# A change to a kernel

A Trainium2 kernel in Tile for eight cores. Each change is traced through the code before it is run; then its result is given, and at the end why.

## The inputs

From the reference program:

~~~python
kernel_name = 'mk_seq_preln_d1_jaxref_r8_dd3721'
_drawn_inputs = setup_float32
def setup_float32(seed: int=0):
    np.random.seed(seed)
    _w = jnp.asarray
    def _L0_attn_setup():
        import jax, jax.numpy as jnp
        import numpy as np
        B, L, D_IN, D_OUT, H, WIN = (1, 256, 128, 128, 16, 64)
        D_H = D_OUT // H
        key = jax.random.key(0)
        ks = jax.random.split(key, 5)
        s = 0.02
        return {'x': jax.random.normal(ks[0], (B, L, D_IN), dtype=jnp.float32), 'Wq': jax.random.normal(ks[1], (D_IN, D_OUT), dtype=jnp.float32) * s, 'Wk': jax.random.normal(ks[2], (D_IN, D_OUT), dtype=jnp.float32) * s, 'Wv': jax.random.normal(ks[3], (D_IN, D_OUT), dtype=jnp.float32) * s, 'Wo': jax.random.normal(ks[4], (D_OUT, D_IN), dtype=jnp.float32) * s}
    _L0_attn_in = _L0_attn_setup()
    def _L0_ffn_setup():
        import jax, jax.numpy as jnp
        import numpy as np
        TOP_K = 2
        CAPACITY_FACTOR = 1.0
        key = jax.random.key(0)
        ks = jax.random.split(key, 4)
        sl, bs, hs, ffn, E = (256, 8, 128, 512, 8)
        x = jax.random.normal(ks[0], (sl, bs, hs), dtype=jnp.float32)
        w_router = jax.random.normal(ks[1], (hs, E), dtype=jnp.float32) * 0.02
        w1 = jax.random.normal(ks[2], (E, hs, ffn), dtype=jnp.float32) * 0.02
        w2 = jax.random.normal(ks[3], (E, ffn, hs), dtype=jnp.float32) * 0.02
        bias = jnp.zeros((1, 1, hs), dtype=jnp.float32)
        return {'x': x, 'w_router': w_router, 'w1': w1, 'w2': w2, 'bias': bias}
    _L0_ffn_in = _L0_ffn_setup()
    _d = {'L0_attn_x': _L0_attn_in['x'], 'L0_attn_Wq': _L0_attn_in['Wq'], 'L0_attn_Wk': _L0_attn_in['Wk'], 'L0_attn_Wv': _L0_attn_in['Wv'], 'L0_attn_Wo': _L0_attn_in['Wo'], 'L0_ffn_w_router': _L0_ffn_in['w_router'], 'L0_ffn_w1': _L0_ffn_in['w1'], 'L0_ffn_w2': _L0_ffn_in['w2'], 'L0_ffn_bias': _L0_ffn_in['bias']}
    _x0 = _d['L0_attn_x']
    _d['L0_attn_x'] = jax.random.normal(jax.random.fold_in(jax.random.key(0), 1), (8, 1024, 128), dtype=_x0.dtype)
    del _x0
    return _d
def setup_float32(seed=0):
    import zlib
    import numpy as np
    out = dict(_drawn_inputs(seed))
    spreads = {'L0_ffn_bias': (0.0, 0.1)}
    factors = {'L0_attn_Wq': 8.0,
     'L0_attn_Wk': 8.0,
     'L0_attn_Wv': 8.0,
     'L0_attn_Wo': 7.971,
     'L0_ffn_w_router': 5.303,
     'L0_ffn_w1': 4.756,
     'L0_ffn_w2': 4.689}
    for name, (base, spread) in spreads.items():
        noise = np.random.default_rng([zlib.crc32(name.encode()), seed]).standard_normal(out[name].shape)
        drawn = base * np.exp(spread * noise) if base else spread * noise
        out[name] = jnp.asarray(drawn.astype(out[name].dtype))
    for name, factor in factors.items():
        out[name] = (out[name] * factor).astype(out[name].dtype)
    return out
def setup_inputs():
    return {k: jnp.asarray(v).astype(jnp.bfloat16) for k, v in setup_float32(0).items()}
~~~

## The kernel

This version passes the check below.

~~~python
import ml_dtypes
import numpy as np
import concourse.bass as bass
from concourse import mybir
F32 = mybir.dt.float32
BF16 = mybir.dt.bfloat16
F16 = mybir.dt.float16
ALU = mybir.AluOpType
AF = mybir.ActivationFunctionType
AX = mybir.AxisListType
CORES = ("core_a", "core_b", "hbm")
SSCALE = 2.0**-16
def input_shard_spec():
    return {"L0_attn_x": (CORES, None, None)}
def _consts():
    p = np.arange(128)
    s = p // 32
    i = p % 32
    ident = np.eye(128)
    selT = (i[:, None] == i[None, :]).astype(np.float32)
    c = np.arange(96)
    age = c[None, :] - i[:, None]
    tri = np.where((age >= 0) & (age < 64), 0.0, -30000.0)
    tri4 = np.tile(tri, (1, 4))
    hm = np.repeat(((p // 8) % 4)[:, None] == np.arange(4)[None, :], 32, axis=1)
    vm = np.repeat(s[:, None] == np.arange(4)[None, :], 8, axis=1)
    ca = np.concatenate([ident, selT, tri4, hm, vm], 1).astype(np.float16)
    iota = np.tile((1000 + np.arange(64))[None, :], (128, 1))
    lstrict = (p[:, None] < p[None, :]).astype(np.float32)
    cb = np.concatenate([lstrict, iota], 1).astype(np.float16)
    tb = np.tile(-1e-6 * np.arange(8), (128, 2))
    cf = tb.astype(np.float32)
    sones = (((np.arange(32) // 8)[None, :] == s[:, None]) * SSCALE).astype(ml_dtypes.bfloat16)
    lt = np.repeat((np.arange(8)[None, :] < np.arange(8)[:, None]), 8, axis=1)
    return ca, cb, cf, sones, lt.astype(np.float32)
def kernel(tc, ins, outs):
    nc = tc.nc
    x, out = ins["L0_attn_x"], outs[0]
    pid = nc.sync.partition_id()
    ca_d, cb_d, cf_d, so_d, lt_d = [nc.inline_tensor(a, name=f"cst{k}") for k, a in enumerate(_consts())]
    Q = range(4)
    with (
        tc.tile_pool(name="w", bufs=1) as wp,
        tc.tile_pool(name="act", bufs=1) as ap,
        tc.tile_pool(name="tmp", bufs=2) as tp,
        tc.tile_pool(name="psb", bufs=2, space=bass.MemoryType.PSUM) as pb,
        tc.tile_pool(name="psa", bufs=2, space=bass.MemoryType.PSUM) as pa,
        tc.tile_pool(name="pss", bufs=2, space=bass.MemoryType.PSUM) as pss,
    ):
        big = lambda: pb.tile([128, 2, 512], F32, name="big")
        accb = lambda: pa.tile([128, 512], F32, name="accb")
        sm = lambda: pss.tile([128, 512], F32, name="sm")
        sm16 = lambda: pss.tile([128, 1024], F16, name="sm16", tag="sm")
        xv = x[0].rearrange("(q p c) d -> p q c d", q=4, c=2)
        xs = [ap.tile([128, 2, 128], BF16, name=f"xs{q}") for q in Q]
        ca = wp.tile([128, 800], F16, name="ca")
        cf = wp.tile([128, 16], F32, name="cf")
        cb = wp.tile([128, 192], F16, name="cb")
        sones = wp.tile([128, 32], BF16, name="sones")
        wqkv = [wp.tile([128, 128], BF16, name=f"wqkv{k}") for k in range(4)]
        wr = wp.tile([128, 8], BF16, name="wr")
        bias = wp.tile([128, 128], BF16, name="bias")
        lt = wp.tile([128, 64], F32, name="lt")
        w1 = wp.tile([128, 8, 512], BF16, name="w1")
        w2 = wp.tile([128, 8, 4, 128], BF16, name="w2")
        nc.sync.dma_start(out=xs[0][:], in_=xv[:, 0])
        nc.scalar.dma_start(out=ca[:, 0:128], in_=ca_d[:, 0:128])
        nc.sync.dma_start(out=xs[1][:], in_=xv[:, 1])
        nc.scalar.dma_start(out=wqkv[0][:], in_=ins["L0_attn_Wq"][:, :])
        nc.sync.dma_start(out=wqkv[1][:], in_=ins["L0_attn_Wk"][:, :])
        nc.scalar.preload_act_table_set("natural_log_exp_and_others")
        nc.sync.dma_start(out=wqkv[2][:], in_=ins["L0_attn_Wv"][:, :])
        nc.sync.dma_start(out=ca[:, 128:800], in_=ca_d[:, 128:800])
        nc.sync.dma_start(out=xs[2][:], in_=xv[:, 2])
        nc.sync.dma_start(out=xs[3][:], in_=xv[:, 3])
        nc.sync.dma_start(out=sones[:], in_=so_d[:, :])
        nc.sync.dma_start(out=wqkv[3][:], in_=ins["L0_attn_Wo"][:, :])
        nc.sync.dma_start(out=wr[:], in_=ins["L0_ffn_w_router"][:, :])
        nc.sync.dma_start(out=cf[:], in_=cf_d[:, :])
        nc.sync.dma_start(out=cb[:], in_=cb_d[:, :])
        nc.sync.dma_start(out=bias[:], in_=ins["L0_ffn_bias"][0].broadcast_to([128, 128]))
        nc.sync.dma_start(out=lt[:], in_=lt_d[bass.ds(pid, 1), :].broadcast_to([128, 64]))
        for e2 in range(2):
            es = slice(4 * e2, 4 * e2 + 4)
            nc.sync.dma_start(out=w1[:, es], in_=ins["L0_ffn_w1"][es].rearrange("e h f -> h e f"))
        for e2 in range(2):
            es = slice(4 * e2, 4 * e2 + 4)
            nc.sync.dma_start(out=w2[:, es], in_=ins["L0_ffn_w2"][es].rearrange("e (f c) h -> f e c h", c=4))
        ident, selT, tri4 = ca[:, 0:128], ca[:, 128:256], ca[:, 256:640]
        hm = ca[:, 640:768].rearrange("p (s i) -> p s i", s=4)
        vm = ca[:, 768:800].rearrange("p (s d) -> p s d", s=4)
        lstrict, iota = cb[:, 0:128], cb[:, 128:192]
        ones = wp.tile([128, 128], F16, name="ones")
        mhalf = wp.tile([128, 2], F32, name="mhalf")
        nc.gpsimd.memset(mhalf[:], -0.5)
        eps = wp.tile([128, 1], F32, name="eps")
        nc.vector.memset(eps[:], 1e-5)
        nc.vector.memset(ones[:], 1.0)
        def bn(src):
            st = tp.tile([128, 2, 6], F32, name="st", bufs=4)
            mv = tp.tile([128, 2, 2], F32, name="mv", bufs=8)
            for c in range(2):
                nc.vector.bn_stats(out=st[:, c], in_=src[:, c])
            for c in range(2):
                nc.vector.bn_aggr(out=mv[:, c], in_=st[:, c])
            return mv
        def rstd_act(mv):
            r = tp.tile([128, 2], F32, name="rstd", bufs=8)
            nc.scalar.activation(r[:], mv[:, :, 1], AF.Ln, bias=eps[:])
            nc.scalar.activation(r[:], r[:], AF.Exp, scale=-0.5)
            return r
        def rstd_pool(mv):
            r = tp.tile([128, 2], F32, name="rstd", bufs=8)
            nc.gpsimd.tensor_scalar(out=r[:], in0=mv[:, :, 1], scalar1=1e-5, scalar2=None, op0=ALU.add)
            nc.gpsimd.tensor_tensor(out=r[:], in0=r[:], in1=mhalf[:], op=ALU.pow)
            return r
        def normalize(src, dst, mv, r):
            for c in range(2):
                nc.vector.tensor_scalar(
                    out=dst[:, c], in0=src[:, c], scalar1=mv[:, c, 0:1], scalar2=r[:, c : c + 1],
                    op0=ALU.subtract, op1=ALU.mult,
                )
        qT = [ap.tile([128, 320], F16, name=f"qT{q}") for q in Q]
        kx = [ap.tile([128, 8, 4, 32], F16, name=f"kx{q}") for q in Q]
        vx = [ap.tile([128, 8, 4, 4, 8], F16, name=f"vx{q}") for q in Q]
        kT = [ap.tile([128, 256], F16, name=f"kT{q}") for q in Q]
        vc = [ap.tile([128, 8, 4, 8], F16, name=f"vc{q}") for q in Q]
        xnT = [ap.tile([128, 256], F16, name=f"xnT{q}") for q in Q]
        nc.gpsimd.memset(qT[3][:, 256:320], 0.0)
        S = {}
        zr = wp.tile([128, 512], F16, name="zr")
        nc.vector.memset(zr[:], 0.0)
        wu = big()
        for k in range(7):
            nc.tensor.matmul(wu[:, 0], zr[:, 0:128], zr[:], start=True, stop=True)
        def h_bn(q):
            S["mv", q] = bn(xs[q])
        def h_rs(q):
            S["r", q] = rstd_act(S["mv", q])
        def h_norm(q):
            xn = tp.tile([128, 2, 128], F16, name="xn", bufs=3)
            normalize(xs[q], xn, S["mv", q], S["r", q])
            S["xn", q] = xn
        def h_T(q):
            ps = sm16()
            for c in range(2):
                nc.tensor.transpose(ps[:, c * 128 : (c + 1) * 128], S["xn", q][:, c], ident)
            S["hps", q] = ps
        def h_xt(q):
            nc.vector.tensor_copy(
                out=xnT[q][:].rearrange("p (t c) -> p c t", c=2),
                in_=S["hps", q][:, 0:256].rearrange("p (c t) -> p c t", c=2),
            )
        def h_qk(q):
            ps = sm()
            S["qk", q] = ps
            nc.tensor.matmul(ps[:, 0:256], wqkv[0][:], xnT[q][:], start=True, stop=True)
            nc.tensor.matmul(ps[:, 256:512], wqkv[1][:], xnT[q][:], start=True, stop=True)
        def h_cp(q):
            ps = S["qk", q]
            nc.scalar.copy(kT[q][:], ps[:, 256:512])
            nc.scalar.copy(qT[q][:, 0:256], ps[:, 0:256])
            if q:
                nc.gpsimd.tensor_copy(out=qT[q - 1][:, 256:320], in_=qT[q][:, 0:64])
        def h_kx(q, lo=0, n=8):
            sh = [128, n, 4, 32]
            nc.vector.tensor_tensor(
                out=kx[q][:, lo : lo + n],
                in0=kT[q][:].rearrange("p (b i) -> p b i", i=32)[:, lo : lo + n].unsqueeze(2).broadcast_to(sh),
                in1=hm.unsqueeze(1).broadcast_to(sh), op=ALU.mult,
            )
        def h_v(q):
            ps = sm()
            for b in range(8):
                for s in range(4):
                    nc.tensor.matmul(
                        ps[32 * s : 32 * s + 32, 32 * b : 32 * b + 32], xnT[q][:, 32 * b : 32 * b + 32],
                        wqkv[2][:].rearrange("p (g s d) -> p g s d", g=4, s=4)[:, :, s], start=True, stop=True,
                    )
            S["v", q] = ps
        def h_vc(q, dve=False):
            ps = S["v", q]
            if dve:
                nc.vector.tensor_copy(out=vc[q][:].rearrange("p b g d -> p (b g d)"), in_=ps[:, 0:256])
            else:
                nc.scalar.copy(vc[q][:].rearrange("p b g d -> p (b g d)"), ps[:, 0:256])
        def h_vx(q):
            sh = [128, 32, 4, 8]
            nc.vector.tensor_tensor(
                out=vx[q][:].rearrange("p b g s d -> p (b g) s d"),
                in0=vc[q][:].rearrange("p b g d -> p (b g) d").unsqueeze(2).broadcast_to(sh),
                in1=vm.unsqueeze(1).broadcast_to(sh), op=ALU.mult,
            )
        acc = [None] * 4
        first = [0] * 4
        tri2 = tri4.rearrange("p (j k c) -> p j k c", j=4, k=3)[:, :, 0:3:2]
        quads = [slice(32 * g, 32 * g + 32) for g in range(4)]
        def sc(G, gp):
            q, u = divmod(G, 2)
            ps = big()
            S["sc", G, gp] = ps
            for gg in range(2):
                r = quads[2 * gp + gg]
                nc.tensor.matmul(
                    ps[:, gg, 0:384].rearrange("p (j k c) -> p j k c", j=4, k=3)[:, :, 0:3:2],
                    selT[r], tri2[r], start=True, stop=False, skip_group_check=True,
                )
            for j in range(4):
                b = 4 * u + j
                for gg in range(2):
                    r = quads[2 * gp + gg]
                    nc.tensor.matmul(
                        ps[:, gg, j * 96 : (j + 1) * 96], kx[q][r, b].rearrange("p s i -> p (s i)"),
                        qT[q][r, b * 32 : b * 32 + 96], start=False, stop=True, skip_group_check=True,
                    )
        def ex_(G, gp):
            P = tp.tile([128, 2, 384], BF16, name="P", bufs=6)
            nc.scalar.activation(P[:], S["sc", G, gp][:, :, 0:384], AF.Exp, scale=8.0**-0.5)
            S["P", G, gp] = P
        def pv(G):
            q, u = divmod(G, 2)
            Ps = [S["P", G, 0], S["P", G, 1]]
            if G == 0:
                acc[0] = accb()
            if u == 1 and q < 3:
                acc[q + 1] = accb()
            for j in range(4):
                b = 4 * u + j
                gb = 8 * q + b
                for qq in (q, q + 1):
                    lo, hi = max(32 * gb, 256 * qq), min(32 * gb + 96, 256 * qq + 256)
                    if lo >= hi or qq > 3:
                        continue
                    for k in range(2):
                        for g in range(4):
                            lhsT = vx[q][:, b, g].rearrange("p s d -> p (s d)") if k == 0 else sones[:]
                            oo = k * 256 - 256 * qq
                            nc.tensor.matmul(
                                acc[qq][quads[g], lo + oo : hi + oo], lhsT,
                                Ps[g // 2][:, g % 2, j * 96 + lo - 32 * gb : j * 96 + hi - 32 * gb],
                                start=(first[qq] < 4), stop=False, skip_group_check=True,
                            )
                            first[qq] += 1
        def warm(q, n):
            for k in range(n):
                nc.tensor.matmul(acc[q][:], zr[:, 0:128], zr[:], start=False, stop=False, skip_group_check=True)
        x2 = [ap.tile([128, 2, 128], F32, name=f"x2{q}") for q in Q]
        xf = [ap.tile([128, 2, 128], F16, name=f"xf{q}") for q in Q]
        sel = ap.tile([128, 4, 2, 8], F16, name="sel")
        lg = ap.tile([128, 4, 2, 8], F32, name="lg")
        m8 = ap.tile([128, 4, 2, 8], F32, name="m8")
        OH = [ap.tile([128, 2, 8, 64], F16, name=f"OH{q}") for q in Q]
        def p_ls(q):
            ls = tp.tile([128, 256], F32, name="ls")
            S["ls", q] = ls
            nc.scalar.activation(ls[:], acc[q][:, 256:512], AF.Ln)
            nc.scalar.activation(ls[:], ls[:], AF.Exp, scale=-1.0)
        def p_ctx(q):
            ls = S["ls", q]
            ctx = ap.tile([128, 256], F16, name=f"ctx{q}")
            nc.vector.scalar_tensor_tensor(
                out=ctx[:], in0=acc[q][:, 0:256], scalar=SSCALE, in1=ls[:], op0=ALU.mult, op1=ALU.mult
            )
            S["ctx", q] = ctx
        def p_wo(q):
            ps = sm()
            S["pps", q] = ps
            for c in range(2):
                nc.tensor.matmul(
                    ps[:, c * 128 : c * 128 + 128], S["ctx", q][:].rearrange("p (t c) -> p c t", c=2)[:, c], wqkv[3][:],
                    start=True, stop=True,
                )
        def p_res(q):
            ps = S["pps", q]
            nc.vector.tensor_tensor(
                out=x2[q][:], in0=ps[:, 0:256].rearrange("p (c d) -> p c d", c=2), in1=xs[q][:], op=ALU.add
            )
            S["mv2", q] = bn(x2[q])
            S["r2", q] = rstd_pool(S["mv2", q])
        def p_norm(q):
            normalize(x2[q], xf[q], S["mv2", q], S["r2", q])
            nc.gpsimd.tensor_tensor(
                out=x2[q][:], in0=x2[q][:], in1=bias[:].unsqueeze(1).broadcast_to([128, 2, 128]), op=ALU.add
            )
        def p_T(q):
            xt_ps = S["pps", q][:, 256:384].bitcast(F16)
            for c in range(2):
                nc.tensor.transpose(xt_ps[:, c * 128 : (c + 1) * 128], xf[q][:, c], ident)
        def p_xf(q):
            ps = S["pps", q]
            xfT = tp.tile([128, 256], F16, name="xfT")
            S["xfT", q] = xfT
            nc.vector.tensor_copy(out=xfT[:], in_=ps[:, 256:384].bitcast(F16))
        def p_lg(q):
            ps = S["pps", q]
            xfT = S["xfT", q]
            for c in range(2):
                nc.tensor.matmul(
                    ps[:, 384 + c * 8 : 392 + c * 8], xfT[:, c * 128 : (c + 1) * 128], wr[:], start=True, stop=True
                )
        def p_rt(q):
            ps = S["pps", q]
            nc.vector.tensor_tensor(
                out=lg[:, q], in0=ps[:, 384:400].rearrange("p (c e) -> p c e", c=2),
                in1=cf[:].rearrange("p (c e) -> p c e", c=2), op=ALU.add,
            )
            for c in range(2):
                nc.vector.max(out=m8[:, q, c], in_=lg[:, q, c])
            nc.vector.tensor_tensor(
                out=sel[:, q], in0=lg[:, q], in1=m8[:, q, :, 1:2].broadcast_to([128, 2, 8]), op=ALU.is_ge
            )
        def p_rk(q):
            ps = S["pps", q]
            nc.tensor.matmul(
                ps[:, 448:464], lstrict, sel[:, q].rearrange("p c e -> p (c e)"), start=True, stop=True
            )
        def p_qv(q):
            ps = S["pps", q]
            qv = tp.tile([128, 16, 2], F16, name="qv", bufs=4)
            S["qv", q] = qv
            nc.vector.scalar_tensor_tensor(
                out=qv[:], in0=sel[:, q].rearrange("p c e -> p (c e)").unsqueeze(2).broadcast_to([128, 16, 2]), scalar=1000.0, in1=ps[:, 448:464].unsqueeze(2).broadcast_to([128, 16, 2]),
                op0=ALU.mult, op1=ALU.add,
            )
        def p_oh(q, eng=None):
            qv = S["qv", q]
            (eng or nc.vector).tensor_tensor(
                out=OH[q][:].rearrange("p c e (j k) -> p (c e) j k", k=2), in0=qv[:].unsqueeze(2).broadcast_to([128, 16, 32, 2]),
                in1=iota.rearrange("p (j k) -> p j k", k=2).unsqueeze(1).broadcast_to([128, 16, 32, 2]), op=ALU.is_equal,
            )
        W16 = ap.tile([128, 64, 2], F16, name="W16")
        ct = ap.tile([128, 8], F32, name="ct")
        cts = ap.tile([128, 8, 8], F32, name="cts")
        rks = ap.tile([128, 64], F32, name="rks")
        ex = ap.tile([128, 8, 8], F32, name="rex")
        def r_cnt():
            cps = sm()
            S["cps"] = cps
            nc.tensor.matmul(cps[:, 0:64], ones[:], sel[:].rearrange("p q c e -> p (q c e)"), start=True, stop=True)
        def r_send(cc, recv):
            cps = S["cps"]
            nc.vector.tensor_reduce(
                out=ct[:], in_=cps[:, 0:64].rearrange("p (a e) -> p e a", e=8), axis=AX.X, op=ALU.add
            )
            S["inc"] = cc.remote_dma_broadcast_einops(cts[:], ct[:], remote_sem=recv, repeat="R p f -> S p R f")
        def r_rank():
            sh = [128, 4, 2, 8]
            rps = sm()
            rv = rps[:, 0:64].rearrange("p (q c e) -> p q c e", q=4, c=2)
            for c in range(2):
                nc.tensor.matmul(
                    rv, lstrict, sel[:, :, c : c + 1].broadcast_to(sh), start=(c == 0), stop=False, skip_group_check=True
                )
            nc.tensor.matmul(rv[:, :, 1], ident, sel[:, :, 0], start=False, stop=False, skip_group_check=True)
            for q in range(3):
                for c in range(2):
                    nc.tensor.matmul(
                        rps[:, 16 * (q + 1) : 64], ones[:],
                        sel[:, q, c : c + 1].broadcast_to([128, 2 * (3 - q), 8]),
                        start=False, stop=False, skip_group_check=True,
                    )
            nc.vector.tensor_copy(out=rks[:], in_=rps[:, 0:64])
        def r_soft():
            l3 = lg[:].rearrange("p q c e -> p (q c) e")
            m3 = m8[:].rearrange("p q c e -> p (q c) e")
            d = tp.tile([128, 8, 8], F32, name="rd")
            nc.vector.tensor_tensor(out=d[:], in0=l3, in1=m3[:, :, 0:1].broadcast_to([128, 8, 8]), op=ALU.subtract)
            t = tp.tile([128, 8, 8], F32, name="rt")
            tanh = nc.scalar.activation(t[:], d[:], AF.Tanh, scale=0.5)
            nc.vector.tensor_scalar(out=d[:], in0=t[:], scalar1=-1.0, scalar2=1.0, op0=ALU.mult, op1=ALU.add)
            nc.vector.reciprocal(out=d[:], in_=d[:])
            nc.vector.scalar_tensor_tensor(out=ex[:], in0=t[:], scalar=1.0, in1=d[:], op0=ALU.add, op1=ALU.mult)
            se = tp.tile([128, 8], F32, name="se")
            nc.vector.tensor_reduce(out=se[:], in_=ex[:], axis=AX.X, op=ALU.add)
            nc.vector.reciprocal(out=se[:], in_=se[:])
            s3 = sel[:].rearrange("p q c e -> p (q c) e")
            nc.vector.tensor_tensor(out=ex[:], in0=ex[:], in1=se[:].unsqueeze(2).broadcast_to([128, 8, 8]), op=ALU.mult)
            nc.vector.tensor_tensor(out=ex[:], in0=ex[:], in1=s3, op=ALU.mult)
        def r_valid(cc, recv):
            cc.wait_inc(recv, S["inc"], acquire=[cts[:]])
            cm = tp.tile([128, 8, 8], F32, name="cm")
            nc.vector.tensor_tensor(out=cm[:], in0=cts[:], in1=lt[:].rearrange("p (a b) -> p a b", a=8), op=ALU.mult)
            base = tp.tile([128, 8], F32, name="base")
            nc.vector.tensor_reduce(out=base[:], in_=cm[:].rearrange("p r e -> p e r"), axis=AX.X, op=ALU.add)
            rk = tp.tile([128, 8, 8], F32, name="rk")
            nc.vector.tensor_tensor(
                out=rk[:], in0=rks[:].rearrange("p (a e) -> p a e", e=8),
                in1=base[:].unsqueeze(1).broadcast_to([128, 8, 8]), op=ALU.add,
            )
            nc.vector.scalar_tensor_tensor(
                out=W16[:], in0=rk[:].rearrange("p a e -> p (a e)").unsqueeze(2).broadcast_to([128, 64, 2]), scalar=2047.5,
                in1=ex[:].rearrange("p a e -> p (a e)").unsqueeze(2).broadcast_to([128, 64, 2]), op0=ALU.is_lt, op1=ALU.mult,
            )
        mine = [ap.tile([128, 256], BF16, name=f"mine{q}") for q in Q]
        every = [ap.tile([128, 8, 256], BF16, name=f"every{q}") for q in Q]
        def f_gather(q):
            xg = tp.tile([128, 8, 2, 64], F16, name="xg")
            S["xg", q] = xg
            ps = big()
            S["gps", q] = ps
            for c in range(2):
                nc.tensor.matmul(
                    ps[:, c], xf[q][:, c], OH[q][:, c].rearrange("p e j -> p (e j)"), start=True, stop=True
                )
        def f_xg(q):
            ps, xg = S["gps", q], S["xg", q]
            nc.scalar.copy(xg[:].rearrange("p e c j -> p c e j"), ps[:].rearrange("p c (e j) -> p c e j", e=8))
        def f_up(q, e2):
            ps = big()
            for ee in range(2):
                e = 2 * e2 + ee
                for f in range(4):
                    nc.tensor.matmul(
                        ps[:, ee, f * 128 : f * 128 + 128], w1[:, e].rearrange("p (f c) -> p c f", c=4)[:, f],
                        S["xg", q][:, e].rearrange("p c j -> p (c j)"), start=True, stop=True,
                    )
            h = tp.tile([128, 2, 4, 128], BF16, name="hT", bufs=12)
            nc.scalar.activation(h[:].rearrange("p a f s -> p a (f s)"), ps[:], AF.Gelu_apprx_tanh)
            S["h", q, e2] = h
        def f_ow(q):
            ow = tp.tile([128, 2, 8, 64], F16, name="ow")
            S["ow", q] = ow
            nc.vector.tensor_tensor(
                out=ow[:].rearrange("p c e (j k) -> p (c e) j k", k=2),
                in0=OH[q][:].rearrange("p c e (j k) -> p (c e) j k", k=2),
                in1=W16[:, 16 * q : 16 * q + 16].unsqueeze(2).broadcast_to([128, 16, 32, 2]), op=ALU.mult,
            )
        def f_oht(q):
            tps = sm16()
            S["tps", q] = tps
            for e in range(8):
                for c in range(2):
                    nc.tensor.transpose(
                        tps[64 * c : 64 * c + 64, 128 * e : 128 * e + 128], S["ow", q][:, c, e], ident
                    )
        def f_ohc(q):
            OHT = tp.tile([128, 8, 128], F16, name="OHT")
            nc.vector.tensor_copy(out=OHT[:].rearrange("p e t -> p (e t)"), in_=S["tps", q][:])
            S["OHT", q] = OHT
        def f_down(q, e2):
            if e2 % 2 == 0:
                S["y", q, e2 // 2] = accb()
            yv = S["y", q, e2 // 2][:].rearrange("p (e d) -> p e d", e=4)
            for ee in range(2):
                e = 2 * e2 + ee
                for f in range(4):
                    nc.tensor.matmul(
                        yv[:, e % 4], S["h", q, e2][:, ee, f], w2[:, e, f], start=(f == 0), stop=(f == 3)
                    )
        def f_ys(q, e4):
            if e4 == 0:
                S["ys", q] = tp.tile([128, 8, 128], F16, name="ys", bufs=3)
            nc.vector.tensor_copy(
                out=S["ys", q][:, 4 * e4 : 4 * e4 + 4], in_=S["y", q, e4][:].rearrange("p (e d) -> p e d", e=4)
            )
        def f_comb(q):
            ops = big()
            S["ops", q] = ops
            for e in range(8):
                for c in range(2):
                    nc.tensor.matmul(
                        ops[:, c, 0:128], S["OHT", q][64 * c : 64 * c + 64, e], S["ys", q][64 * c : 64 * c + 64, e],
                        start=(e == 0), stop=(e == 7),
                    )
        def f_out(q):
            ops = S["ops", q]
            nc.vector.tensor_tensor(
                out=mine[q][:].rearrange("p (c d) -> p c d", c=2), in0=ops[:, :, 0:128], in1=x2[q][:], op=ALU.add
            )
        def ship(q, cc, sem):
            inc = cc.remote_dma_broadcast_einops(every[q][:], mine[q][:], remote_sem=sem, repeat="R p f -> S p R f")
            cc.wait_inc(sem, inc, acquire=[every[q][:]])
            nc.sync.dma_start(
                out=out[:, 256 * q : 256 * q + 256, :].rearrange("r (p c) d -> p r (c d)", c=2), in_=every[q][:]
            )
        ET = mybir.EngineType
        with tc.collective(
            replica_groups=[list(range(8))], shared_outs=[cts[:]] + [e[:] for e in every], sems=5
        ) as cc, tc.manual_schedule(engines={ET.PE, ET.Activation, ET.DVE}):
            h_bn(0)
            h_bn(1)
            h_rs(0)
            h_rs(1)
            h_norm(0)
            h_T(0)
            h_xt(0)
            h_qk(0)
            h_norm(1)
            h_T(1)
            h_v(0)
            h_cp(0)
            h_vc(0)
            h_xt(1)
            h_qk(1)
            h_kx(0, 0, 4)
            h_cp(1)
            sc(0, 0)
            sc(0, 1)
            ex_(0, 0)
            h_kx(0, 4, 4)
            h_bn(2)
            h_bn(3)
            h_v(1)
            ex_(0, 1)
            h_vx(0)
            h_kx(1)
            h_rs(2)
            h_rs(3)
            h_vc(1)
            sc(1, 0)
            sc(1, 1)
            ex_(1, 0)
            ex_(1, 1)
            h_norm(2)
            h_T(2)
            h_norm(3)
            pv(0)
            h_xt(2)
            h_vx(1)
            h_T(3)
            sc(2, 0)
            h_qk(2)
            h_cp(2)
            sc(2, 1)
            ex_(2, 0)
            ex_(2, 1)
            h_xt(3)
            h_kx(2)
            pv(1)
            h_qk(3)
            h_v(2)
            sc(3, 0)
            warm(1, 1)
            sc(3, 1)
            h_cp(3)
            h_vc(2, True)
            ex_(3, 0)
            ex_(3, 1)
            h_vx(2)
            h_kx(3)
            pv(2)
            h_v(3)
            h_vc(3, True)
            sc(4, 0)
            p_ls(0)
            p_ctx(0)
            ex_(4, 0)
            sc(4, 1)
            ex_(4, 1)
            h_vx(3)
            pv(3)
            p_wo(0)
            p_res(0)
            sc(5, 0)
            warm(2, 1)
            p_ls(1)
            p_ctx(1)
            ex_(5, 0)
            sc(5, 1)
            ex_(5, 1)
            pv(4)
            p_wo(1)
            p_norm(0)
            p_T(0)
            p_xf(0)
            p_res(1)
            sc(6, 0)
            p_lg(0)
            p_rt(0)
            sc(6, 1)
            ex_(6, 0)
            ex_(6, 1)
            pv(5)
            p_rk(0)
            p_norm(1)
            p_qv(0)
            sc(7, 0)
            p_T(1)
            p_ls(2)
            p_oh(0)
            p_ctx(2)
            ex_(7, 0)
            sc(7, 1)
            ex_(7, 1)
            p_wo(2)
            pv(6)
            p_xf(1)
            p_res(2)
            p_lg(1)
            p_rt(1)
            f_gather(0)
            f_xg(0)
            pv(7)
            p_rk(1)
            p_ls(3)
            nc.scalar.preload_act_table_set("gelu_apprx_tanh_and_others")
            p_norm(2)
            p_ctx(3)
            p_qv(1)
            f_up(0, 0)
            p_T(2)
            p_wo(3)
            p_oh(1)
            p_xf(2)
            p_res(3)
            p_lg(2)
            f_gather(1)
            p_rt(2)
            p_rk(2)
            f_xg(1)
            f_up(0, 1)
            p_norm(3)
            p_T(3)
            p_qv(2)
            f_down(0, 0)
            p_xf(3)
            p_lg(3)
            f_up(0, 2)
            p_rt(3)
            f_down(0, 1)
            r_cnt()
            p_rk(3)
            r_send(cc, cc.sems[0])
            p_qv(3)
            f_ys(0, 0)
            f_up(0, 3)
            f_down(0, 2)
            p_oh(2)
            f_up(1, 0)
            f_down(0, 3)
            r_rank()
            f_ys(0, 1)
            r_soft()
            f_up(1, 1)
            f_down(1, 0)
            f_gather(2)
            f_xg(2)
            f_up(1, 2)
            f_down(1, 1)
            f_ys(1, 0)
            p_oh(3)
            f_up(1, 3)
            f_down(1, 2)
            f_up(2, 0)
            f_down(1, 3)
            r_valid(cc, cc.sems[0])
            f_ow(0)
            f_ys(1, 1)
            f_up(2, 1)
            f_oht(0)
            f_ohc(0)
            f_down(2, 0)
            f_gather(3)
            f_xg(3)
            f_up(2, 2)
            f_ow(1)
            f_comb(0)
            f_out(0)
            ship(0, cc, cc.sems[1])
            f_down(2, 1)
            f_ys(2, 0)
            f_oht(1)
            f_up(2, 3)
            f_ohc(1)
            f_down(2, 2)
            f_ow(2)
            f_up(3, 0)
            f_comb(1)
            f_out(1)
            ship(1, cc, cc.sems[2])
            f_down(2, 3)
            f_ys(2, 1)
            f_ow(3)
            f_up(3, 1)
            f_oht(2)
            f_ohc(2)
            f_down(3, 0)
            f_up(3, 2)
            f_comb(2)
            f_out(2)
            ship(2, cc, cc.sems[3])
            f_down(3, 1)
            f_ys(3, 0)
            f_oht(3)
            f_ohc(3)
            f_up(3, 3)
            f_down(3, 2)
            f_down(3, 3)
            f_ys(3, 1)
            f_comb(3)
            f_out(3)
            ship(3, cc, cc.sems[4])
~~~

## The check

Each version is built for the chip and then run in the instruction-level simulator with its race detector on. The run must end, and the outputs must be finite and agree with the reference within bounds. A version can fail by a data race, a semaphore race, a deadlock, NaN or inf, wrong values, a read of memory that it has not written, or a refusal by the build. The simulator fills memory that was never written with NaN and refuses most reads of bytes that still belong to an earlier tile. Tile gives a tile its slot at its first write; tiles of one tag take their slots in the order in which the code first writes them, while other ready work may be reordered; a deadlock over slots is found when the kernel is built. The race detector takes semaphore waits and drains, with what follows from them, as order. Queue order serves between TensorE's matmuls and transposes, except in the row-tile case below; on another engine it does not order a compute instruction's write after an earlier compute instruction's read, whatever the distance. It also counts as data races, when nothing orders them, two engines on one PSUM bank and 32-partition quadrant, reads included; two matmuls from different row tiles of one tiling mode into one bank and quadrant; and two Pool instructions in which different Q7 cores both read or both write the same 16 partitions, the cores being counted from each operand's start partition. A wait on an engine's compute instruction covers its earlier compute instructions. Most reads of SBUF or PSUM bytes last written under another tensor's name are refused, padding included.

## Change 1, to the kernel above

~~~diff
--- before.py
+++ after.py
@@ -25,7 +25,7 @@
     hm = np.repeat(((p // 8) % 4)[:, None] == np.arange(4)[None, :], 32, axis=1)
     vm = np.repeat(s[:, None] == np.arange(4)[None, :], 8, axis=1)
     ca = np.concatenate([ident, selT, tri4, hm, vm], 1).astype(np.float16)
-    iota = np.tile((1000 + np.arange(64))[None, :], (128, 1))
+    iota = np.tile((1000 + np.arange(128))[None, :], (128, 1))
     lstrict = (p[:, None] < p[None, :]).astype(np.float32)
     cb = np.concatenate([lstrict, iota], 1).astype(np.float16)
     tb = np.tile(-1e-6 * np.arange(8), (128, 2))
@@ -39,6 +39,7 @@
     pid = nc.sync.partition_id()
     ca_d, cb_d, cf_d, so_d, lt_d = [nc.inline_tensor(a, name=f"cst{k}") for k, a in enumerate(_consts())]
     Q = range(4)
+    ET = mybir.EngineType
     with (
         tc.tile_pool(name="w", bufs=1) as wp,
         tc.tile_pool(name="act", bufs=1) as ap,
@@ -55,7 +56,7 @@
         xs = [ap.tile([128, 2, 128], BF16, name=f"xs{q}") for q in Q]
         ca = wp.tile([128, 800], F16, name="ca")
         cf = wp.tile([128, 16], F32, name="cf")
-        cb = wp.tile([128, 192], F16, name="cb")
+        cb = wp.tile([128, 256], F16, name="cb")
         sones = wp.tile([128, 32], BF16, name="sones")
         wqkv = [wp.tile([128, 128], BF16, name=f"wqkv{k}") for k in range(4)]
         wr = wp.tile([128, 8], BF16, name="wr")
@@ -89,7 +90,7 @@
         ident, selT, tri4 = ca[:, 0:128], ca[:, 128:256], ca[:, 256:640]
         hm = ca[:, 640:768].rearrange("p (s i) -> p s i", s=4)
         vm = ca[:, 768:800].rearrange("p (s d) -> p s d", s=4)
-        lstrict, iota = cb[:, 0:128], cb[:, 128:192]
+        lstrict, iota = cb[:, 0:128], [cb[:, 128:192], cb[:, 192:256]]
         ones = wp.tile([128, 128], F16, name="ones")
         mhalf = wp.tile([128, 2], F32, name="mhalf")
         nc.gpsimd.memset(mhalf[:], -0.5)
@@ -250,6 +251,8 @@
         lg = ap.tile([128, 4, 2, 8], F32, name="lg")
         m8 = ap.tile([128, 4, 2, 8], F32, name="m8")
         OH = [ap.tile([128, 2, 8, 64], F16, name=f"OH{q}") for q in Q]
+        OH = OH + [ap.tile([128, 2, 8, 64], F16, name="OHx")] * 4
+        xf = xf + xf
         def p_ls(q):
             ls = tp.tile([128, 256], F32, name="ls")
             S["ls", q] = ls
@@ -323,13 +326,14 @@
                 op0=ALU.mult, op1=ALU.add,
             )
         def p_oh(q, eng=None):
-            qv = S["qv", q]
+            qv = S["qv", q % 4]
             (eng or nc.vector).tensor_tensor(
                 out=OH[q][:].rearrange("p c e (j k) -> p (c e) j k", k=2), in0=qv[:].unsqueeze(2).broadcast_to([128, 16, 32, 2]),
-                in1=iota.rearrange("p (j k) -> p j k", k=2).unsqueeze(1).broadcast_to([128, 16, 32, 2]), op=ALU.is_equal,
+                in1=iota[q // 4].rearrange("p (j k) -> p j k", k=2).unsqueeze(1).broadcast_to([128, 16, 32, 2]), op=ALU.is_equal,
             )
         W16 = ap.tile([128, 64, 2], F16, name="W16")
         ct = ap.tile([128, 8], F32, name="ct")
+        ovf = ap.tile([128, 1], mybir.dt.int32, name="ovf")
         cts = ap.tile([128, 8, 8], F32, name="cts")
         rks = ap.tile([128, 64], F32, name="rks")
         ex = ap.tile([128, 8, 8], F32, name="rex")
@@ -343,6 +347,25 @@
                 out=ct[:], in_=cps[:, 0:64].rearrange("p (a e) -> p e a", e=8), axis=AX.X, op=ALU.add
             )
             S["inc"] = cc.remote_dma_broadcast_einops(cts[:], ct[:], remote_sem=recv, repeat="R p f -> S p R f")
+        def r_flag():
+            nc.vector.tensor_reduce(out=ovf[:], in_=S["cps"][:, 0:64], axis=AX.X, op=ALU.max)
+        def r_over():
+            rv = nc.values_load(ovf[0:1, 0:1], engines=(ET.PE, ET.Activation, ET.DVE), min_val=0, max_val=128)
+            with tc.If(rv > 64):
+                for q in range(4, 8):
+                    p_oh(q)
+                    f_gather(q)
+                    f_xg(q)
+                    f_ow(q)
+                    f_oht(q)
+                    f_ohc(q)
+                    for e2 in range(4):
+                        f_up(q, e2)
+                        f_down(q, e2)
+                        if e2 % 2:
+                            f_ys(q, e2 // 2)
+                    f_comb(q)
+                    f_out(q)
         def r_rank():
             sh = [128, 4, 2, 8]
             rps = sm()
@@ -423,7 +446,7 @@
             nc.vector.tensor_tensor(
                 out=ow[:].rearrange("p c e (j k) -> p (c e) j k", k=2),
                 in0=OH[q][:].rearrange("p c e (j k) -> p (c e) j k", k=2),
-                in1=W16[:, 16 * q : 16 * q + 16].unsqueeze(2).broadcast_to([128, 16, 32, 2]), op=ALU.mult,
+                in1=W16[:, 16 * (q % 4) : 16 * (q % 4) + 16].unsqueeze(2).broadcast_to([128, 16, 32, 2]), op=ALU.mult,
             )
         def f_oht(q):
             tps = sm16()
@@ -464,6 +487,9 @@
                     )
         def f_out(q):
             ops = S["ops", q]
+            if q >= 4:
+                nc.vector.tensor_tensor(out=x2[q - 4][:], in0=ops[:, :, 0:128], in1=x2[q - 4][:], op=ALU.add)
+                return
             nc.vector.tensor_tensor(
                 out=mine[q][:].rearrange("p (c d) -> p c d", c=2), in0=ops[:, :, 0:128], in1=x2[q][:], op=ALU.add
             )
@@ -473,7 +499,6 @@
             nc.sync.dma_start(
                 out=out[:, 256 * q : 256 * q + 256, :].rearrange("r (p c) d -> p r (c d)", c=2), in_=every[q][:]
             )
-        ET = mybir.EngineType
         with tc.collective(
             replica_groups=[list(range(8))], shared_outs=[cts[:]] + [e[:] for e in every], sems=5
         ) as cc, tc.manual_schedule(engines={ET.PE, ET.Activation, ET.DVE}):
@@ -621,6 +646,7 @@
             r_cnt()
             p_rk(3)
             r_send(cc, cc.sems[0])
+            r_flag()
             p_qv(3)
             f_ys(0, 0)
             f_up(0, 3)
@@ -644,6 +670,7 @@
             f_up(2, 0)
             f_down(1, 3)
             r_valid(cc, cc.sems[0])
+            r_over()
             f_ow(0)
             f_ys(1, 1)
             f_up(2, 1)
~~~

### Trace

1. The diff, hunk by hunk.
   - `iota` constant grows from 64 to 128 columns, values 1000..1127, so `cb` is [128,256] F16.
   - `ET` is defined earlier; its later definition goes.
   - `cb` tile becomes 256 wide; `iota` becomes a list of two 64-column views.
   - `OH` gains four entries that are one tile `OHx`; `xf` is doubled by reference.
   - `p_oh` reads `S["qv", q % 4]` and `iota[q // 4]`.
   - New int32 tile `ovf` [128,1].
   - `r_flag` reduces the `cps` bank to `ovf`; `r_over` loads it into registers and runs passes q=4..7 under `tc.If(rv > 64)`.
   - `f_ow` indexes `W16` with `q % 4`; `f_out` adds into `x2[q-4]` for q>=4.
   - Calls: `r_flag()` after `r_send`, `r_over()` after `r_valid`.

2. Constants. `np.concatenate([lstrict, iota], 1)` gives 128+128 = 256 columns, and `cb[:]` is 256 wide, so `nc.sync.dma_start(out=cb[:], in_=cb_d[:, :])` matches. 1127 is below 2048, so fp16 holds each value exactly. `iota[0]` is columns 128..191, the old values; `iota[1]` is 192..255, values 1064..1127. The only reader of `iota` is `p_oh`, which now indexes the list with 0 for q<4 and 1 for q in 4..7.

3. Does the second one-hot select the right tokens? `qv` is 1000*sel + rank. A selected token of rank 64..127 has 1064..1127 and meets exactly one column of `iota[1]`; an unselected one has at most 127 and meets none. The two passes are disjoint, and `xf[q]` for q=4 is `xf[0]`.

4. Lifetime of `qv`. `bufs=4`, and just four tiles are made, q=0..3. Their last reads move into the block; no fifth tile asks for a slot. Closed by `name="qv", bufs=4`.

5. `r_flag`. `ovf` is written by VectorE from `cps[:, 0:64]`, PSUM fp32. `cps` was filled by `r_cnt` across all 64 columns and all partitions (ones is 128 wide). Max along the free axis is a legal VectorE reduction, and counts up to 128 convert to int32 exactly. Does it clash with PE in that bank? Between `r_cnt` and `r_flag` PE runs `p_rk(3)`, which writes `pps` of q=3, another tile and so another bank. The next sm tile is `rps` in `r_rank`; by then `p_qv(3)` has finished with `pps(3)`, and either slot it takes carries Tile's wait for its readers, `r_flag` included.

6. `r_over`'s load. `values_load(ovf[0:1, 0:1], engines=(PE, Activation, DVE), ...)` reads one int32 that `r_flag` wrote whole, under the same name. The cross-engine waits are Tile's. The engines inside the block: `p_oh`, `f_ow`, `f_ohc`, `f_ys`, `f_out` on VectorE; `f_gather`, `f_up`, `f_oht`, `f_down`, `f_comb` on TensorE; `f_xg` and the Gelu on ScalarE. None uses GpSimd or a DMA, so the three registers cover every engine that branches. No remote send sits in the block, so cores taking different branches leave the collective counts alone.

7. Slots at entry, as the block is a unit placed before `f_ow(0)` and `f_ys(1, 1)`.
   - accb, 2 slots: `y(1,1)` was written by `f_down(1, 2)` and `f_down(1, 3)`, and its reader `f_ys(1, 1)` stands after the block. One slot is held. `y(1,0)` was read by `f_ys(1, 0)`, so one is free. Can one slot serve the block? For q=4: `f_down(4,0)` takes it, `f_down(4,1)` fills it, `if e2 % 2: f_ys(q, e2 // 2)` reads it; then `f_down(4,2)` asks for `y(4,1)`. The slot comes from a free pool, so the one just released serves. Middle q=5 and last q=7 repeat it, ending with `f_ys(7,1)`.
   - ys, 3 slots: `ys(0)` and `ys(1)` live past the block. `ys(4)` takes the third and is last read by `f_comb(4)`, before `f_ys(5,0)`.
   - xg, 2 slots: `xg(2)` is held for `f_up(2, 1)` onward; `xg(1)` ended at `f_up(1, 3)`. `xg(4)` takes that slot, last read by `f_up(4,3)`, before `f_xg(5)`.
   - hT, 12 slots: only `h(2,0)` is held.
   - big, 2 slots: `f_up(2, 0)`'s bank pair is read by its Gelu, before the block; each use inside is read before the block needs a third.
   - sm, 2 slots: `cps`, `rps`, `pps(3)` are all read already. ow and OHT have no live tile at entry.

8. A strict rotation of accb would hand `y(4,1)` the slot of `y(1,1)` and wait on `f_ys(1, 1)` behind the block. Tile allocates from free slots at the first write, so that cycle does not form.

9. `OHx` is shared by four passes. `p_oh(5)` writes what `f_gather(4)` on TensorE and `f_ow(4)` on VectorE read. Both are traced earlier under the same tile name, so a write-after-read wait is emitted; `f_ow(4)` precedes `f_oht(4)` through `ow`.

10. `f_out` for q=4..7: `in0=ops[:, :, 0:128]` is the only PSUM input, `x2[q-4]` is SBUF fp32 and also the output, element for element. The earlier writers of `x2` are `p_res` and the GpSimd bias add in `p_norm`, the last being `p_norm(3)`, traced well before. Later readers are `f_out(0..3)`, after the block, so a taken block is summed into the final output and a skipped one leaves `x2` as it was.

11. `W16` indices: q=7 gives 48..63, inside 64 columns, written by `r_valid` directly before. `ex` inside it is already masked by `sel`, so the added weights match the first pass.

12. PSUM inside the block. `f_comb(4)` places rows 0..63 into `ops[:, 0]` and rows 64..127 into `ops[:, 1]`, separate banks, so the two row tiles never share one. `f_gather(5)` goes to the other big slot or waits for `f_out(4)`.

13. Values if skipped. Experts average 32 of 128 tokens per chunk, and the passing code holds only 64 slots, so the branch is probably not taken; then every output byte comes from the old path. If it is taken, steps 3, 10 and 11 give the missing tokens.

14. SBUF growth is 2 KiB for `OHx`, 128 bytes in `cb`, and one small tile; the large tiles are far below the limit.

15. Weighing. No certain fault appears. The riskiest new access is `y(4,1)` asking for accb while `y(1,1)` is held, closed by `f_ys(q, e2 // 2)` freeing the single slot first. How the builder joins a branch inside `manual_schedule` and a collective is not in the printed lines, which is the residual risk. The forecast is a pass.

Verdict before the run: it passes the check (chance of passing: 68 in 100).

### Result

The version deadlocked.

~~~text
concourse.bass_interp.DeadlockException: Deadlock detected!
Tile xg_1356 (needed by I-1354, BassTileConditionalBlock from kernel.py::354) is waiting for a slot of tag 'xg' (without tag= or offset=, a tile's tag is its name) of pool 'tmp' (bufs=2); only 1 of that tag's slots is held (by xg_1268), but this control-flow block can't start until as many are free as its body uses.
If the tiles on a line above must be live at the same time, raise bufs= for their tag or give some of them another tag.
Core 0, ins I-1860, InstTensorTensor from kernel.py::446 deadlocked waiting for instruction I-1740, InstTensorTensor from kernel.py::446 to start in instruction I-1860
Core 0, ins I-1860, InstTensorTensor from kernel.py::446 deadlocked waiting for instruction I-1354, BassTileConditionalBlock from kernel.py::354 to start in instruction I-1860
Core 0, ins I-1861, InstTensorCopy from kernel.py::476 deadlocked waiting for instruction I-1860, InstTensorTensor from kernel.py::446 to start in instruction I-1861
Core 0, ins I-1863, InstMatmult from kernel.py::436 deadlocked waiting for instruction I-1354, BassTileConditionalBlock from kernel.py::354 to start in instruction I-1863
Core 0, ins I-1863, InstMatmult from kernel.py::436 deadlocked waiting for instruction I-1842, InstMatmult from kernel.py::484 to start in instruction I-1863
Core 0, ins I-1864, InstMatmult from kernel.py::436 deadlocked waiting for instruction I-1863, InstMatmult from kernel.py::436 to start in instruction I-1864
Core 0, ins I-1864, InstMatmult from kernel.py::436 deadlocked waiting for instruction I-1842, InstMatmult from kernel.py::484 to start in instruction I-1864
Core 0, ins I-1865, InstMatmult from kernel.py::436 deadlocked waiting for instruction I-1863, InstMatmult from kernel.py::436 to start in instruction I-1865
Core 0, ins I-1865, InstMatmult from kernel.py::436 deadlocked waiting for inst
~~~

## Trying a fix

The message says conditional block I-1354 (`kernel.py::354`) needs tile xg_1356 while xg_1268 holds one of two `xg` slots, and cannot start until as many are free as its body uses. `f_gather(2)` made the held tile; its last reader, `f_up(2, 3)`, follows `r_over()`, the call that the change set there. I-1860, likely `f_ow(0)`, waits for the block, so nothing frees the slot. The message is cut off. By the same rule `hT` fails through `h(2,0)`, `ys` through `ys(0)` and `ys(1)`, and accb through `y(1,1)`. A repair must leave every slot free. Separate SBUF tags do so without reordering; PSUM's eight banks are all taken, so here `f_ys(1, 1)` goes before `r_over()`.

~~~diff
--- before.py
+++ after.py
@@ -418,5 +418,5 @@
         every = [ap.tile([128, 8, 256], BF16, name=f"every{q}") for q in Q]
         def f_gather(q):
-            xg = tp.tile([128, 8, 2, 64], F16, name="xg")
+            xg = tp.tile([128, 8, 2, 64], F16, name="xg", tag="xg" if q < 4 else "xgx")
             S["xg", q] = xg
             ps = big()
@@ -438,5 +438,7 @@
                         S["xg", q][:, e].rearrange("p c j -> p (c j)"), start=True, stop=True,
                     )
-            h = tp.tile([128, 2, 4, 128], BF16, name="hT", bufs=12)
+            h = tp.tile(
+                [128, 2, 4, 128], BF16, name="hT", tag="hT" if q < 4 else "hTx", bufs=12 if q < 4 else 2
+            )
             nc.scalar.activation(h[:].rearrange("p a f s -> p a (f s)"), ps[:], AF.Gelu_apprx_tanh)
             S["h", q, e2] = h
@@ -473,5 +475,5 @@
         def f_ys(q, e4):
             if e4 == 0:
-                S["ys", q] = tp.tile([128, 8, 128], F16, name="ys", bufs=3)
+                S["ys", q] = tp.tile([128, 8, 128], F16, name="ys", tag="ys" if q < 4 else "ysx", bufs=3)
             nc.vector.tensor_copy(
                 out=S["ys", q][:, 4 * e4 : 4 * e4 + 4], in_=S["y", q, e4][:].rearrange("p (e d) -> p e d", e=4)
@@ -671,7 +673,7 @@
             f_down(1, 3)
             r_valid(cc, cc.sems[0])
+            f_ys(1, 1)
             r_over()
             f_ow(0)
-            f_ys(1, 1)
             f_up(2, 1)
             f_oht(0)
~~~

At entry the block's own tags `xgx`, `hTx` and `ysx` are empty, both accb slots are released, the second by `f_ys(1, 1)`, and big, sm, `ow` and `OHT` hold nothing unread. The new tags add 4, 4 and 6 KiB per partition, which fits; PSUM stays at eight banks. Inside, every tile is read before its slot is wanted again. What remains is a fault that the deadlock hid: the register load, or the joined branch inside the manual schedule. A pass is more likely. Chance of passing: 77 in 100.

The patched version passed the check.

The run confirms that the block finds its slots with the three new tags and with `f_ys(1, 1)` ahead of `r_over()`; the patched version was not run on a chip. It cures the fault for the check and costs 14 KiB per partition and the freedom to run `f_ys(1, 1)` after the block. "`hT` fails", like `ys` and accb, was not tested alone. "A repair must leave every slot free" is stricter than the message, which asks for as many free slots of a tag as the body uses. The branch was likely not taken, so its values are unproven.

## Why change 1 failed

The deciding rule comes from the message: for a tag whose tiles in the body are all first written there, a control-flow block starts only once as many slots are free as its body uses. `tc.manual_schedule` keeps TensorE in written order, so a reader written after the block cannot free a slot for it. Before the change no block existed: the same calls of `f_xg` and `f_up` took slots one tile at a time.

On a chip. The build stops while the instructions are being ordered, so no program exists and nothing reaches a chip.

The trace in hindsight. Step 7 went wrong. It said "`xg(4)` takes that slot, last read by `f_up(4,3)`, before `f_xg(5)`", and so assumed that one free slot, recycled inside the block, was enough to start it. It had already noted that `xg(2)` was "held for `f_up(2, 1)` onward". It also called the block a unit, without asking what a unit needs at its start.

Its entries for accb, `ys` and `hT` leave the same question open: eight accb tiles on two slots with `y(1,1)` held, four `ys` on three with two held, sixteen `hT` on twelve with `h(2,0)` held. Those tags would likely meet the same rule; the message names only `xg`, and none of them was run alone. Recycling inside a block is allowed: the patched version serves the block's four `xg` tiles from the two slots of `xgx`. What failed is that only one of the two `xg` slots was free at entry.

Step 8 then closed the right kind of cycle by appeal to first-write allocation, to which the message adds a condition for a control-flow block. Step 15 repeated the mistake: it took the request of `y(4,1)` for accb as closed because `f_ys(q, e2 // 2)` frees the single slot inside the body, which does not help a block that must find its slots free before it starts.

To carry over. When helpers that allocate pool tiles are called inside a `tc.If` under a manual order, count, for each tag whose tiles in the body are all first written there, the slots the whole body uses, and compare with the slots free at entry. The slots can be fewer than the body's tiles, since they are reused inside, but more than the tiles live at one time. A tile whose last reader is ordered after the block keeps its slot throughout.
